# A change to a kernel

A Trainium2 kernel in raw Bass for eight cores. Each change is traced through the code before it is run; then its result is given, and at the end why.

## The inputs

From the reference program:

~~~python
kernel_name = 'mk_cond_seq_d2_seqx_r4_e12c2b'
~~~

The reference program's inputs, by name, type and shape, before any split over the cores:

~~~text
x: float32 [8, 512, 288]
cond_1152: float32 [8, 288]
L0_cond_W_qkv: float32 [288, 864]
L0_cond_b_qkv: float32 [864]
L0_cond_W_proj: float32 [288, 288]
L0_cond_b_proj: float32 [288]
L0_cond_W_fc1: float32 [288, 1152]
L0_cond_b_fc1: float32 [1152]
L0_cond_W_fc2: float32 [1152, 288]
L0_cond_b_fc2: float32 [288]
L0_cond_W_ada: float32 [288, 1728]
L0_cond_b_ada: float32 [1728]
L1_cond_ln1_w: float32 [288]
L1_cond_ln1_b: float32 [288]
L1_cond_wq: float32 [288, 288]
L1_cond_wk: float32 [288, 288]
L1_cond_wv: float32 [288, 288]
L1_cond_wo: float32 [288, 288]
L1_cond_wo_b: float32 [288]
L1_cond_ln2_w: float32 [288]
L1_cond_ln2_b: float32 [288]
L1_cond_fc1_w: float32 [288, 1152]
L1_cond_fc1_b: float32 [1152]
L1_cond_fc2_w: float32 [1152, 288]
L1_cond_fc2_b: float32 [288]
L1_cond_ada_w: float32 [288, 1728]
L1_cond_ada_b: float32 [1728]
~~~

## The kernel

This version passes the check below. Parts that the changes do not touch are left out, as marked.

~~~python
import numpy as np
import concourse.bass as bass
from concourse import mybir
from contextlib import ExitStack
F32 = mybir.dt.float32
F32R = mybir.dt.float32r
ALU = mybir.AluOpType
ACT = mybir.ActivationFunctionType
AX = mybir.AxisListType
CORES, LAYERS = 8, 2
TOK, C, HEADS = 512, 288, 16
HD = C // HEADS
FF = 4 * C
P = 128
TT = TOK // P
HALF = TOK // 2
HT = HALF // P
TAIL = C - 2 * P
CREP = 2 * P + 3 * TAIL
KT_TAIL = 3 * TAIL + 2
FT = FF // P
PAIRS = (FT + 1) // 2
HP = HEADS // 2
SIDE = 64
SLOTS = 3
Q_PARTS = (0, 0, 1)
K_PARTS = (0, 1, 0)
KS = SLOTS * HD
KM = KS + 2
QK_UNITS = (((0, 0, 6), (0, 6, 6)), ((0, 12, 4), (1, 12, 4)), ((1, 0, 6), (1, 6, 6)))
QK_RING = 2
STACKS = ((2, ((0, 0), (0, 1))), (2, ((0, 2), (1, 0))), (2, ((1, 1), (1, 2))), (1, ((0, 0), (0, 1))),
          (1, ((1, 0), (1, 1))), (0, ((0, 0), (0, 1))), (0, ((0, 2), (1, 0))), (0, ((1, 1), (1, 2))))
GROUP = 4
GROUPS = HEADS // GROUP
VW = HD + 1
VPAD = (HEADS - 1) * VW + 32
PER_PAIR = 4
PER_GROUP = 2 * GROUP
NS = 2 * GROUPS * PER_GROUP
AHEAD = 13
BLOCKS = NS // GROUP
MX_RING = 4
W_RING = 3
SCALE = float(HD) ** -0.5
EPS = (1e-6, 1e-5)
(W_QKV0, W_QKV1, W_QKV_TAIL, W_PROJ, W_PROJ_TAIL, W_FC1_0, W_FC1_1, W_FC1_TAIL,
 W_FC2_0, W_FC2_1, W_FC2_2) = range(11)
CHUNKS = 11
TAILS = (W_QKV_TAIL, W_PROJ_TAIL, W_FC1_TAIL)
GATED = {W_PROJ: 0, W_PROJ_TAIL: 0, W_FC2_0: 1, W_FC2_1: 1, W_FC2_2: 1}
FC2_TILES = {W_FC2_0: (0, 4), W_FC2_1: (4, 8), W_FC2_2: (8, 9)}
ADA_ROWS = ((0, 1), (3,), (4,))
ADA_GATE = (None, 2, 5)
def pair_heads(unit, tile, lp):
    which, first, _ = QK_UNITS[unit][tile]
    return which, first // 2 + lp
def stack_of(which, p):
    return next(e for e, (u, ab) in enumerate(STACKS) if any(pair_heads(u, *x) == (which, p) for x in ab))
def schedule():
    steps = [("ada_c",), ("ada_load", 0, 0), ("w_load", 0, 0), ("w_load", 0, 1), ("w_load", 0, 2), ("consts",),
             ("ada_load", 0, 1), ("ada_load", 0, 2), ("b2_load",),
             ("ln", 0, 0, 0), ("w_split", 0, 0), ("w_split", 0, 1), ("w_split", 0, 2),
             ("tr", 0, 0, 0), ("ada_row", 0, 0), ("ada_t", 0, 0), ("mod", 0, 0, 0), ("split", 0, 0, 0), ("ln", 0, 0, 1)]
    steps += qk_steps(0, 0) + v_steps(0, 0) + [("w_load", 0, c) for c in FIRST_LOADS]
    steps += pre_steps(0, 1)[1:] + qk_steps(0, 1)
    steps += [("ada_gate", 0, 2), ("ada_row", 0, 1), ("ada_t", 0, 1), ("ada_row", 0, 2), ("ada_t", 0, 2), ("ada_gate", 0, 5),
              ("b2_gate", 0), ("ada_load", 1, 0)]
    steps += [("w_split", 0, W_PROJ), ("w_split", 0, W_PROJ_TAIL)]
    for layer in range(LAYERS):
        at = attention_steps(layer)
        extra = {t: [] for t in range(-AHEAD, NS)}
        for off, step in first_half_rest(layer):
            extra[off].append(step)
        if layer == 0:
            for off, step in ADA_AT:
                extra[off].append(step)
            for c in range(W_PROJ):
                extra[36 + 4 * c].append(("w_load", 1, c))
                extra[42 + 4 * c].append(("w_split", 1, c))
            for c in FIRST_LOADS:
                extra[58].append(("w_load", 1, c))
        for c, at_load, at_split in LATER_WEIGHTS[layer]:
            if at_load is not None:
                extra[at_load].append(("w_load", layer, c))
            extra[at_split].append(("w_split", layer, c))
        for off, step in early_half(layer):
            extra[EARLY_AT + off].append(step)
        steps.append(("attention", layer))
        for t in range(-AHEAD, NS):
            steps += at[t] + extra[t]
        for t in range(NS, NS + 8):
            steps += at[t]
        steps.append(("attention_end", layer))
        steps += late_steps(layer)
    return steps
def layer_start(layer, chunk):
    return layer == 0 and chunk in (W_QKV0, W_QKV1)
def split_counts(layer, chunk):
    tails = sum(n in TAILS for n in range(chunk + 1))
    return (CHUNKS - len(TAILS)) * layer + chunk + 1 - tails, len(TAILS) * layer + tails
def pre_steps(layer, h):
    return [("ln", 0, layer, h), ("tr", 0, layer, h), ("mod", 0, layer, h), ("split", 0, layer, h)]
def sel_steps(layer, h, unit):
    return [("sel", layer, h, e) for e, (u, _) in enumerate(STACKS) if u == unit]
def qk_steps(layer, h):
    if h == 1:
        return [("qk", layer, h, 2), ("qk_out", layer, h, 2)] + sel_steps(layer, h, 2)
    return ([("qk", layer, h, 2), ("qk", layer, h, 1), ("qk_out", layer, h, 2)] + sel_steps(layer, h, 2)
            + [("qk_out", layer, h, 1), ("qk", layer, h, 0)] + sel_steps(layer, h, 1) + [("qk_out", layer, h, 0)]
            + sel_steps(layer, h, 0))
def first_half_rest(layer):
    at = [(-AHEAD, ("v", layer, HT)), (-AHEAD + 1, ("v_out", layer, HT)), (-AHEAD + 1, ("v", layer, HT + 1)),
          (-AHEAD + 2, ("v_out", layer, HT + 1))]
    t = -AHEAD + 3
    for u in (1, 0):
        at += [(t, ("qk", layer, 1, u)), (t + 1, ("qk_out", layer, 1, u))]
        t += 3
        for step in sel_steps(layer, 1, u):
            at.append((t, step))
            t += 2
    return at
def v_steps(layer, h):
    tiles = [HT * h + i for i in range(HT)]
    return [("v", layer, tt) for tt in tiles] + [("v_out", layer, tt) for tt in tiles]
def early_half(layer):
    at = [(0, ("tro", layer, 0)), (1, ("tro_hi", layer, 0)), (1, ("tro_lo", layer, 0)),
          (3, ("proj", layer, 0)), (4, ("proj", layer, 1)), (5, ("x1", layer, 0)), (6, ("x1", layer, 1)),
          (7, ("ln", 1, layer, 0)), (11, ("tr", 1, layer, 0)), (13, ("mod", 1, layer, 0)), (14, ("split", 1, layer, 0))]
    for u in range(PAIRS):
        at += [(16 + 2 * u, ("fc1", layer, 0, u)), (17 + 2 * u, ("fc1_out", layer, 0, u))]
    return at
def late_steps(layer):
    late = (HT, HT + 1)
    steps = [("gelu", layer, 0), ("tro", layer, 1), ("tro_hi", layer, 1), ("tro_lo", layer, 1)]
    steps += [("hsplit", layer, 0, c) for c in range(3)]
    steps += [("proj", layer, tt) for tt in late] + [("x1", layer, tt) for tt in late]
    steps += [("ln", 1, layer, 1), ("fc2", layer, 0), ("x2", layer, 0), ("tr", 1, layer, 1), ("mod", 1, layer, 1),
              ("split", 1, layer, 1), ("fc2", layer, 1), ("x2", layer, 1)]
    more = layer < LAYERS - 1
    if more:
        steps.append(("ln", 0, layer + 1, 0))
    for u in range(PAIRS + 1):
        if u < PAIRS:
            steps.append(("fc1", layer, 1, u))
        if u >= 1:
            steps.append(("fc1_out", layer, 1, u - 1))
    if more:
        steps += pre_steps(layer + 1, 0)[1:3]
    steps += [("hsplit", layer, 1, c) for c in range(3)]
    if more:
        steps += [pre_steps(layer + 1, 0)[3], ("w_split", layer + 1, W_PROJ), ("w_split", layer + 1, W_PROJ_TAIL),
                  ("w_load", layer + 1, W_FC1_1), ("w_load", layer + 1, W_FC1_TAIL)]
    if more:
        qk = qk_steps(layer + 1, 0)
        steps += [("fc2", layer, HT), ("x2", layer, HT), ("fc2", layer, HT + 1), ("x2", layer, HT + 1)]
        steps += qk[:6] + [("ln", 0, layer + 1, 1)] + qk[6:] + v_steps(layer + 1, 0)
        steps += pre_steps(layer + 1, 1)[1:] + qk_steps(layer + 1, 1)
        steps.append(("w_split", layer + 1, W_FC1_TAIL))
    else:
        steps += [("fc2", layer, tt) for tt in late] + [("x2", layer, tt) for tt in late]
    return steps
def attention_steps(layer):
    at = {t: [] for t in range(-AHEAD, NS + 8)}
    for t in range(-AHEAD, NS):
        if t >= 0:
            at[t].append(("s2", layer, t))
        s = t + AHEAD
        if s < NS:
            at[t].append(("s1", layer, s))
            if s % PER_PAIR == PER_PAIR - 1:
                m = s // PER_PAIR
                at[t + 1].append(("mx_hi", layer, m))
                at[t + 2].append(("mx_lo", layer, m))
                at[t + 3].append(("mx", layer, m))
                at[t + 4].append(("mx_out", layer, m))
    for n in range(BLOCKS):
        at[GROUP * n + 5 if n < BLOCKS - 1 else NS].append(("pv", layer, n))
        if n % 2:
            end = GROUP * n + 6 if n < BLOCKS - 1 else NS
            at[end].append(("o_out", layer, n // 2))
            at[end + 1].append(("ot", layer, n // 2))
            at[end + 2].append(("o_norm", layer, n // 2))
    return at
FIRST_LOADS = (W_PROJ, W_PROJ_TAIL, W_FC1_0)
LATER_WEIGHTS = (
    ((W_FC1_0, None, -10), (W_FC1_1, -11, -2), (W_FC1_TAIL, -11, 0), (W_FC2_0, -8, 8), (W_FC2_1, 2, 16), (W_FC2_2, 3, 24)),
    ((W_FC1_0, None, -12), (W_FC1_1, None, -8), (W_FC2_0, -10, 2), (W_FC2_1, -6, 10), (W_FC2_2, -6, 16)))
EARLY_AT = 38
ADA_AT = ((-8, ("ada_row", 1, 0)), (-7, ("ada_load", 1, 1)), (-6, ("ada_t", 1, 0)), (4, ("ada_gate", 1, 2)),
          (5, ("ada_row", 1, 1)), (6, ("ada_load", 1, 2)), (7, ("ada_t", 1, 1)), (16, ("ada_row", 1, 2)),
          (17, ("ada_gate", 1, 5)), (18, ("ada_t", 1, 2)), (19, ("b2_gate", 1)))
STEPS = schedule()
NBANK = 8
S1_BANKS, S2_BANKS, PV_BANK, LIN_BANKS = (0, 1, 2), (3, 4), 5, (6, 7)
WIDE_BANKS = (6, 7, 0, 1, 2, 3, 4)
BANK = {}
def bank_units():
    had = [0] * NBANK
    turn = {}
    def add(ring, *unit):
        n = turn.get(ring, 0)
        turn[ring] = n + 1
        b = ring[n % len(ring)]
        BANK[unit] = (b, had[b])
        had[b] += 1
    lin = WIDE_BANKS
    for s in STEPS:
        if s[0] == "attention":
            lin = LIN_BANKS
        elif s[0] == "attention_end":
            lin = WIDE_BANKS
        elif s[0] == "s1":
            add(S1_BANKS, *s)
        elif s[0] == "s2":
            add(S2_BANKS, *s)
        elif s[0] == "pv" and s[2] % 2 == 0:
            add((PV_BANK,), "pv", s[1], s[2] // 2)
        elif s[0] == "tr":
            add(lin, "tr_main", *s[1:])
            add(lin, "tr_tail", *s[1:])
        elif s[0] == "tro":
            add(lin, "tro_main", *s[1:])
            add(lin, "tro_tail", *s[1:])
        elif s[0] in ("qk", "sel", "v", "proj", "fc1", "fc2", "ot", "mx", "ada_row", "ada_t", "ada_gate"):
            add(lin, *s)
bank_units()
def two_layers(nc, x_in, cond, mask_in, ident_in, W, out):
    ctx = ExitStack()
    with ctx:
        def sb(name, shape, dt=F32):
            return ctx.enter_context(nc.sbuf_tensor(name, list(shape), dt))
        def sem(name):
            return ctx.enter_context(nc.semaphore(name))
        def sems(name, count):
            return [sem(f"{name}{n}") for n in range(count)]
        w_qkv = sb("w_qkv", (P, 5, 3 * C), F32R)
        w_proj = sb("w_proj", (P, 5, C), F32R)
        w_fc1 = sb("w_fc1", (P, 5, FF), F32R)
        w_fc2 = sb("w_fc2", (P, 2, FT, C), F32R)
        w_stage = sb("w_stage", (P, W_RING, FF))
        q_stack = sb("q_stack", (P, HP, TOK), F32R)
        k_stack = sb("k_stack", (P, HP, TOK), F32R)
        qk_hi = sb("qk_hi", (P, QK_RING, 2, HALF), F32R)
        qk_lo = sb("qk_lo", (P, QK_RING, 2, HALF), F32R)
        sel = sb("sel", (P, 2, 2, 3, P), F32R)
        v_sb = sb("v_sb", (P, TT, VPAD))
        probs = sb("probs", (P, 2, GROUP, TOK))
# ... lines 249 to 257 left out
        stats = sb("stats", (P, 2, HT, 6))
        mv = sb("mv", (P, 2, HT, 2))
        veps = sb("veps", (P, 2, HT))
        rstd = sb("rstd", (P, 2, HT))
        neghalf = sb("neghalf", (P, HT))
        mx = sb("mx", (P, MX_RING, 2, 2))
        mx_part = sb("mx_part", (P, MX_RING, 2, 2, 2), F32R)
        mx_rows = hid[0:4, 0, 0:MX_RING, :]
# ... lines 266 to 270 left out
        def ada_buf(layer, pair):
            return ada_bufs[2 if layer else pair]
# ... lines 273 to 281 left out
        ps_bank = [ctx.enter_context(nc.psum_tensor(f"ps{n}", [P, TOK], F32)) for n in range(NBANK)]
# ... lines 283 to 293 left out
        pv_half = sem("pv_half")
        osum_done, on_ready, tro_hi = sem("osum_done"), sem("on_ready"), sem("tro_hi")
        gb_done, gelu_done = sem("gb_done"), sem("gelu_done")
        hid_hi, hid_lo_dve, hid_lo_pool = sem("hid_hi"), sem("hid_lo_dve"), sem("hid_lo_pool")
        stored = sem("stored")
        def wait(eng, s, value):
            if value > 0:
                eng.wait_ge(s, value)
        def bank_to_fill(eng, *unit):
            b, n = BANK[unit]
            wait(eng, bank_free[b], n)
            return ps_bank[b], bank_done[b]
        def bank_filled(eng, *unit):
            b, n = BANK[unit]
            eng.wait_ge(bank_done[b], n + 1)
            return ps_bank[b], bank_free[b]
        def taken_out(eng, *unit):
            b, n = BANK[unit]
            eng.wait_ge(bank_free[b], n + 1)
        def qk_use(layer, h, u):
            units = [s for s in STEPS if s[0] == "qk"]
            return units.index(("qk", layer, h, u))
        def qk_unit_before(n):
            return [s for s in STEPS if s[0] == "qk"][n][1:]
        def last_stack(layer, h, u):
            return ("sel", layer, h, max(e for e, (v, _) in enumerate(STACKS) if v == u))
        def ln_before(n, layer, h):
            norms = [s[1:] for s in STEPS if s[0] == "ln"]
            at = norms.index((n, layer, h))
            return norms[at - 1] if at else None
        def pair_no(layer, m):
            return NS // PER_PAIR * layer + m
        def pv_read(eng, layer, n):
            if n % 2 == 0:
                eng.wait_ge(pv_half, BLOCKS // 2 * layer + n // 2 + 1)
            else:
                bank_filled(eng, "pv", layer, n // 2)
        def weights_ready(eng, layer, chunk):
            main, tail = split_counts(layer, chunk)
            eng.wait_ge(w_low, main)
            eng.wait_ge(w_tail, tail)
# ... lines 335 to 360 left out
        def chunk_in(layer, chunk):
            n = CHUNKS * layer + chunk
            loads = sum(len(chunk_dmas(*divmod(m, CHUNKS))) for m in range(n + 1) if m % W_RING == n % W_RING)
            return w_in[n % W_RING], 16 * loads
        def stage(layer, chunk):
            return w_stage[:, (CHUNKS * layer + chunk) % W_RING, :]
        def qkv_over(eng):
            for tt in range(TT):
                taken_out(eng, "v", 0, tt)
            for h in range(2):
                for u in range(len(QK_UNITS)):
                    taken_out(eng, "qk", 0, h, u)
        block = ctx.enter_context(nc.Block())
        @block.sync
        def _(sp):
# ... lines 376 to 378 left out
            def load_ada(layer, pair):
                cols = slice(2 * C * pair, 2 * C * (pair + 1))
                w, b, buf, landed = W[layer]["ada"], W[layer]["b_ada"], ada_buf(layer, pair), ada_in[2 if layer else pair]
                if layer == 1:
                    before = (0, 2) if pair == 0 else (1, pair - 1)
                    taken_out(sp, "ada_row", *before)
                    if ADA_GATE[before[1]] is not None:
                        taken_out(sp, "ada_gate", before[0], ADA_GATE[before[1]])
                sp.dma_start(buf[:, 0:2, :], w[0:2 * P, cols].rearrange("(k p) n -> p k n", p=P)).then_inc(landed, 16)
                sp.dma_start(buf[0:TAIL, 2, :], w[2 * P:C, cols]).then_inc(landed, 16)
                sp.dma_start(buf[TAIL:TAIL + 1, 2, :], b[cols].rearrange("(o n) -> o n", o=1)).then_inc(landed, 16)
            def load_b2(layer):
                sp.dma_start(gate_b2[:, layer, :], W[layer]["b_fc2"].rearrange("(o n) -> o n", o=1).to_broadcast([P, C])).then_inc(b2_in, 16)
            def load_chunk(layer, chunk):
                n = CHUNKS * layer + chunk
                if n >= W_RING:
                    main, tail = split_counts(*divmod(n - W_RING, CHUNKS))
                    wait(sp, w_low, main)
                    wait(sp, w_tail, tail)
                for cols, rows, src in chunk_dmas(layer, chunk):
                    dst = w_stage[rows, n % W_RING, cols]
                    if src.shape[0] > P:
                        dst, src = dst.rearrange("p (k n) -> p k n", n=C), src.rearrange("(k p) n -> p k n", p=P)
                    sp.dma_start(dst, src).then_inc(w_in[n % W_RING], 16)
            def load_x(h):
                sp.dma_start(x[:, HT * h:HT * (h + 1), :],
                             x_in[0, HALF * h:HALF * (h + 1), :].rearrange("(t p) n -> p t n", p=P)).then_inc(x_in_sem[h], 16)
# ... lines 406 to 438 left out
        def _(pe):
            mm, tr = nc.tensor.matmul, nc.tensor.transpose
            pairs = [(0, 0), (1, 1), (2, 0), (3, 1), (0, 2), (1, 3)]
            def split_products(ps, left, right):
                for i, (a, w) in enumerate(pairs):
                    mm(ps, left(a if left.acts else w), right(w if left.acts else a), start=(i == 0), stop=False)
                return mm(ps, left(4), right(4), start=False, stop=True)
            class Acts:
                def __init__(self, kind, tok):
                    self.tile, self.tok, self.acts = hact[kind], tok, True
                def __call__(self, k):
                    return self.tile[0:P if k < 4 else KT_TAIL, k, self.tok]
            class Weights:
                def __init__(self, tile, cols):
                    self.tile, self.cols, self.acts = tile, cols, False
                def __call__(self, k):
                    return self.tile[0:P if k < 4 else KT_TAIL, k, self.cols]
            def transposes(src, main, tail):
                ps, done = bank_to_fill(pe, *main)
                for f in range(2):
                    for i in range(HT):
                        last = tr(ps[:, HALF * f + P * i:HALF * f + P * (i + 1)], src[:, i, P * f:P * (f + 1)], ident[:, :])
                last.then_inc(done, 1)
                ps, done = bank_to_fill(pe, *tail)
                for i in range(HT):
                    last = tr(ps[0:3 * TAIL, P * i:P * (i + 1)], src[:, i, 2 * P:CREP], ident[:, :])
                last.then_inc(done, 1)
            pe.wait_ge(const_in, 16)
            for step in STEPS:
# ... lines 468 to 492 left out
                elif kind == "ada_t":
# ... lines 494 to 497 left out
                    for f in range(2):
                        tr(ps[:, 64 * f:64 * f + n], ada_rows[0:n, P * f:P * (f + 1)], ident[0:n, 0:n])
                    tr(ps[0:3 * TAIL, 128:128 + n], ada_rows[0:n, 2 * P:CREP], ident[0:n, 0:n]).then_inc(done, 1)
                elif kind == "tr":
                    n, layer, h = args
# ... lines 503 to 629 left out
        def _(act):
            fn = nc.scalar.activation
            gelu = (ACT.Gelu_apprx_tanh, ACT.Gelu)
            for step in STEPS:
# ... lines 634 to 677 left out
                elif kind == "qk_out":
# ... lines 679 to 685 left out
                    fn(qk_hi[0:rows, n % QK_RING, :, :].rearrange("p b n -> p (b n)"), ps[0:rows, :], ACT.Copy).then_inc(qkh_done, 1)
                elif kind == "sel" and args[2] % 2 == 0:
                    layer, h, e = args
                    u, both = STACKS[e]
                    which, p = pair_heads(u, *both[0])
                    if layer:
                        taken_out(act, "s2", layer - 1, NS - 1)
                        bank_filled(act, "s2", layer - 1, NS - 1)
                    ps, free = bank_filled(act, *step)
                    fn((q_stack, k_stack)[which][:, p:p + 2, HALF * h:HALF * (h + 1)],
# ... lines 696 to 705 left out
                elif kind == "mx_hi":
                    layer, m = args
                    no = pair_no(layer, m)
                    taken_out(act, "s1", layer, PER_PAIR * m + PER_PAIR - 1)
                    fn(mx_part[:, no % MX_RING, :, :, 0], mx[:, no % MX_RING, :, :], ACT.Copy).then_inc(mx_hi, 1)
                elif kind == "mx_out":
                    layer, m = args
                    no = pair_no(layer, m)
                    wait(act, mx_in[no % MX_RING], 32 * (no // MX_RING))
                    if layer and m == 0:
                        bank_filled(act, "fc2", layer - 1, TT - 1)
                    ps, free = bank_filled(act, "mx", layer, m)
                    fn(mx_rows[:, no % MX_RING, :], ps[0:4, 0:HALF], ACT.Copy).then_inc(free, 1)
                elif kind == "s2":
                    layer, t = args
                    n = t // GROUP
                    ps, free = bank_filled(act, *step)
                    if t % GROUP == 0:
# ... lines 724 to 727 left out
                        else:
                            taken_out(act, "ada_row", 0, n)
                            if n:
                                taken_out(act, "ada_gate", 0, 2)
                    fn(probs[:, n % 2, t % GROUP, :], ps[:, :], ACT.Exp, scale=SCALE).then_inc(free, 1)
                elif kind == "o_out":
                    layer, g = args
                    G = 2 * GROUPS * layer + g
                    ps, free = bank_filled(act, "pv", layer, g)
                    if G:
                        bank_filled(act, "ot", *divmod(G - 1, 2 * GROUPS))
                    fn(o_sb[:, :], ps[:, 0:HALF], ACT.Copy).then_inc(free, 1)
                elif kind == "tro_hi":
                    layer, h = args
                    ps, _ = bank_filled(act, "tro_main", layer, h)
                    fn(hact[1][:, 0:2, :].rearrange("p f n -> p (f n)"), ps[:, :], ACT.Copy).then_inc(tro_hi, 1)
                    ps, _ = bank_filled(act, "tro_tail", layer, h)
                    fn(hact[1][0:3 * TAIL, 4, :], ps[0:3 * TAIL, 0:HALF], ACT.Copy).then_inc(tro_hi, 1)
                elif kind == "fc1_out":
                    layer, h, u = args
                    H = 2 * layer + h
                    if u == 0:
# ... lines 750 to 752 left out
                        else:
                            taken_out(act, "ada_row", 1, 2)
                            taken_out(act, "ada_gate", 1, 5)
                    ps, free = bank_filled(act, "fc1", layer, h, u)
                    size = HALF * (min(2 * u + 2, FT) - 2 * u)
                    fn(uf[:, TOK * u:TOK * u + size], ps[:, 0:size], gelu[layer] if h else ACT.Copy).then_inc(free, 1)
                elif kind == "gelu" and args[1] == 0:
                    layer, h = args
                    for u in range(PAIRS):
                        taken_out(act, "fc1", layer, h, u)
                    for c in range(3):
                        part = uf[:, 3 * HALF * c:3 * HALF * (c + 1)]
                        fn(part, part, gelu[layer]).then_inc(gelu_done, 1)
        @block.vector
        def _(dve):
            v = nc.vector
            v.memset(csil[:, :, :], 0.0).then_inc(zeroed, 1)
            v.memset(ln_wb[:, :, :], 0.0).then_inc(zeroed, 1)
            v.memset(neghalf[:, :], -0.5)
            v.memset(mod_a[:, :, :, :], 0.0)
            v.memset(mod_b[:, :, :, :], 0.0)
            v.memset(hact[0][96:P, 4, :].bitcast(F32), 1.0)
            v.memset(hact[1][96:P, 4, :].bitcast(F32), 1.0)
            v.memset(v_sb[:, :, :], 0.0).then_inc(v_ones, 1)
            dve.wait_ge(v_ones, 1)
            def norm(n, layer, h):
                H = 2 * layer + h
                st, avg, src = stats[:, n, :, :], mv[:, n, :, :], x[:, HT * h:HT * (h + 1), :]
                if n == 1:
                    for tt in range(HT * h, HT * (h + 1)):
                        taken_out(dve, "proj", layer, tt)
                elif layer == 0:
                    dve.wait_ge(x_in_sem[h], 16)
                else:
                    for tt in range(HT * h, HT * (h + 1)):
                        taken_out(dve, "fc2", layer - 1, tt)
                for i in range(HT):
                    last = v.bn_stats(st[:, i, :], src[:, i, :])
                last.then_inc(ln_step[n], 1)
                dve.wait_ge(ln_step[n], 3 * H + 1)
                for i in range(HT):
                    last = v.bn_aggr(avg[:, i, :], st[:, i, :])
                last.then_inc(ln_step[n], 1)
                dve.wait_ge(ln_step[n], 3 * H + 2)
                v.tensor_scalar(veps[:, n, :], avg[:, :, 1], EPS[layer], None, ALU.add).then_inc(ln_step[n], 1)
                dve.wait_ge(rstd_done[n], H + 1)
                before = ln_before(n, layer, h)
                if before:
                    bank_filled(dve, "tr_tail", *before)
                for i in range(HT):
                    v.tensor_scalar(xn[:, i, 0:2 * P], src[:, i, 0:2 * P], avg[:, i, 0:1], rstd[:, n, i:i + 1], ALU.subtract, ALU.mult)
                    last = v.tensor_scalar(xn[:, i, 2 * P:CREP].rearrange("p (r n) -> p r n", n=TAIL),
                                           src[:, i, None, 2 * P:C].to_broadcast([P, 3, TAIL]),
                                           avg[:, i, 0:1], rstd[:, n, i:i + 1], ALU.subtract, ALU.mult)
                last.then_inc(xn_ready[n], 1)
            for step in STEPS:
                kind, args = step[0], step[1:]
                if kind == "ada_c":
                    dve.wait_ge(cond_exp, 1)
                    v.tensor_scalar(csil[:, 2, :], csil[:, 1, :], 1.0, None, ALU.add).then_inc(cond_step, 1)
                    dve.wait_ge(cond_step, 1)
                    v.reciprocal(csil[:, 1, :], csil[:, 2, :]).then_inc(cond_step, 1)
                    dve.wait_ge(cond_step, 2)
                    v.tensor_tensor(csil[:, 3, :], csil[:, 0, :], csil[:, 1, :], ALU.mult).then_inc(cond_step, 1)
# ... lines 817 to 820 left out
                    v.memset(v_sb[:, :, 0:HEADS * VW].rearrange("p t (h d) -> p t h d", d=VW)[:, :, :, HD:VW], 1.0).then_inc(v_ones, 1)
                elif kind == "ada_t":
                    layer, pair = args
                    ps, free = bank_filled(dve, *step)
# ... lines 825 to 832 left out
                    if layer == 1 and pair != 1:
                        norm_of = pair // 2
                        taken_out(dve, "ada_t", layer, pair)
                        dve.wait_ge(ln_in, 16 * 16)
                        a, b = mod_a[:, layer, norm_of, :], mod_b[:, layer, norm_of, :]
# ... lines 838 to 841 left out
                        v.tensor_tensor(a, a, ln_wb[:, 2 * norm_of, :], ALU.mult).then_inc(ada_step, 1)
                elif kind == "w_split" and args[1] in TAILS:
                    layer, chunk = args
                    dve.wait_ge(*chunk_in(layer, chunk))
# ... lines 846 to 849 left out
                    dst, cols = {W_QKV_TAIL: (w_qkv, 3 * C), W_PROJ_TAIL: (w_proj, C), W_FC1_TAIL: (w_fc1, FF)}[chunk]
                    k = split_counts(layer, chunk)[1]
                    raw = stage(layer, chunk)[0:rows, 0:cols]
                    if layer and chunk == W_QKV_TAIL:
                        qkv_over(dve)
                    if layer and chunk == W_FC1_TAIL:
                        taken_out(dve, "fc1", 0, 1, PAIRS - 1)
                    if chunk in GATED:
                        dve.wait_ge(gate_ready, layer + 1)
                        v.tensor_tensor(raw, raw, gate[0:rows, layer, 0, :], ALU.mult).then_inc(w_tail_step, 1)
                        dve.wait_ge(w_tail_step, 4 * layer + 2)
                    if rows < KT_TAIL:
                        v.memset(dst[3 * TAIL:KT_TAIL, 4, 0:cols].bitcast(F32), 0.0)
                    v.tensor_copy(dst[0:rows, 4, 0:cols], raw).then_inc(w_tail_step, 1)
                    dve.wait_ge(w_tail_step, 4 * layer + (1, 3, 4)[TAILS.index(chunk)])
                    stacked = dst[0:rows, 4, 0:cols]
                    v.scalar_tensor_tensor(out=stacked, in0=stacked.bitcast(F32), scalar=lomask[0:rows, 0:1], in1=raw,
                                           op0=ALU.mult, op1=ALU.add).then_inc(w_tail, 1)
                elif kind == "ln":
                    norm(*args)
                elif kind == "split":
                    n, layer, h = args
                    H = 2 * layer + h
                    taken_out(dve, "tr_main", *args)
                    taken_out(dve, "tr_tail", *args)
                    if n == 0 and H:
                        before = divmod(H - 1, 2)
                        for tt in range(HT * before[1], HT * (before[1] + 1)):
                            bank_filled(dve, "v", before[0], tt)
                        for u in range(len(QK_UNITS)):
                            bank_filled(dve, "qk", *before, u)
                    tile, whole, r = hact[n], hf, 3 * TAIL
                    v.tensor_copy(tile[:, 0:2, :], whole[:, 0:2, :]).then_inc(hi_done[n], 1)
                    v.tensor_copy(tile[0:r, 4, :], whole[0:r, 2, :]).then_inc(hi_done[n], 1)
                    dve.wait_ge(hi_done[n], 2 * H + 1)
                    v.tensor_tensor(tile[:, 2:4, :], whole[:, 0:2, :], tile[:, 0:2, :].bitcast(F32), ALU.subtract).then_inc(lo_done[n], 1)
                    dve.wait_ge(hi_done[n], 2 * H + 2)
                    mid = tile[TAIL:2 * TAIL, 4, :]
                    v.tensor_tensor(mid, whole[TAIL:2 * TAIL, 2, :], mid.bitcast(F32), ALU.subtract).then_inc(lo_done[n], 1)
                elif kind == "qk_out":
                    layer, h, u = args
                    n = qk_use(layer, h, u)
                    rows = HD * QK_UNITS[u][0][2]
                    ps, free = bank_filled(dve, "qk", layer, h, u)
                    dve.wait_ge(qkh_done, n + 1)
                    v.tensor_tensor(qk_lo[0:rows, n % QK_RING, :, :].rearrange("p b n -> p (b n)"), ps[0:rows, :],
                                    qk_hi[0:rows, n % QK_RING, :, :].rearrange("p b n -> p (b n)").bitcast(F32),
                                    ALU.subtract).then_inc(free, 1)
                elif kind == "sel" and args[2] % 2:
                    layer, h, e = args
                    u, both = STACKS[e]
                    which, p = pair_heads(u, *both[0])
                    if layer:
                        bank_filled(dve, "s2", layer - 1, NS - 1)
                    ps, free = bank_filled(dve, *step)
                    v.tensor_copy((q_stack, k_stack)[which][:, p:p + 2, HALF * h:HALF * (h + 1)],
                                  ps[:, :].rearrange("p (b n) -> p b n", b=2)).then_inc(free, 1)
                elif kind == "s1":
                    layer, s = args
                    m, qt, i = s // PER_PAIR, s // 2 % 2, s % 2
                    no = pair_no(layer, m)
                    ps, free = bank_filled(dve, *step)
                    if s % PER_PAIR == 0:
                        wait(dve, mx_lo, no - MX_RING + 1)
                    v.tensor_reduce(mx[:, no % MX_RING, qt, i:i + 1], ps[:, :], AX.X, ALU.max, negate=True).then_inc(free, 1)
                elif kind == "mx_lo":
                    layer, m = args
                    no = pair_no(layer, m)
                    r = no % MX_RING
                    taken_out(dve, "s1", layer, PER_PAIR * m + PER_PAIR - 1)
                    dve.wait_ge(mx_hi, no + 1)
                    v.tensor_tensor(mx_part[:, r, :, :, 1], mx[:, r, :, :], mx_part[:, r, :, :, 0].bitcast(F32),
                                    ALU.subtract).then_inc(mx_lo, 1)
                elif kind == "o_norm":
                    layer, g = args
                    G, gg = 2 * GROUPS * layer + g, g % GROUPS
                    ps, free = bank_filled(dve, "ot", layer, g)
                    o = ps[:, 0:HALF].rearrange("p (t h c) -> p t h c", t=HT, c=32)
                    if G:
                        taken_out(dve, "ot", *divmod(G - 1, 2 * GROUPS))
                    v.reciprocal(osum[:, :, :, :], o[:, :, :, HD:HD + 1]).then_inc(osum_done, 1)
                    dve.wait_ge(osum_done, G + 1)
# ... lines 932 to 936 left out
                    if gg == GROUPS - 1:
                        taken_out(dve, "ot", layer, g)
                        v.tensor_copy(on[:, :, C:CREP].rearrange("p t (a n) -> p t a n", n=TAIL),
                                      on[:, :, None, 2 * P:C].to_broadcast([P, HT, 2, TAIL])).then_inc(on_ready, 1)
                elif kind == "tro_lo":
                    layer, h = args
                    H = 2 * layer + h
                    ps, free = bank_filled(dve, "tro_main", layer, h)
                    dve.wait_ge(tro_hi, 2 * H + 1)
                    v.tensor_tensor(hact[1][:, 2:4, :].rearrange("p f n -> p (f n)"), ps[:, :],
                                    hact[1][:, 0:2, :].rearrange("p f n -> p (f n)").bitcast(F32), ALU.subtract).then_inc(free, 1)
                    ps, free = bank_filled(dve, "tro_tail", layer, h)
                    dve.wait_ge(tro_hi, 2 * H + 2)
                    mid = hact[1][TAIL:2 * TAIL, 4, :]
                    v.tensor_tensor(mid, ps[TAIL:2 * TAIL, 0:HALF], mid.bitcast(F32), ALU.subtract).then_inc(free, 1)
                elif kind in ("x1", "x2"):
                    layer, tt = args
                    if kind == "x2":
                        dve.wait_ge(gb_done, 2 * layer + tt // HT + 1)
                    ps, free = bank_filled(dve, "proj" if kind == "x1" else "fc2", layer, tt)
                    v.tensor_tensor(x[:, tt, :], x[:, tt, :], ps[:, 0:C], ALU.add).then_inc(free, 1)
                elif kind == "hsplit":
                    layer, h, c = args
                    H = 2 * layer + h
                    if h == 0:
                        dve.wait_ge(gelu_done, 3 * layer + c + 1)
                        bank_filled(dve, "s2", layer, NS - 1)
                    else:
                        for u in range(3 * c // 2, (3 * c + 2) // 2 + 1):
                            taken_out(dve, "fc1", layer, h, u)
                    part = uf[:, 3 * HALF * c:3 * HALF * (c + 1)].rearrange("p (f n) -> p f n", n=HALF)
                    high, low = (hid[:, a, 3 * c:3 * c + 3, :] for a in range(2))
# ... lines 969 to 973 left out
        def _(pool):
            g = nc.gpsimd
            g.memset(qk_hi[:, :, :, :].bitcast(F32), 1.0)
            g.memset(qk_lo[:, :, :, :].bitcast(F32), 0.0).then_inc(qk_ones, 1)
            g.memset(sel[:, :, :, :, :].bitcast(F32), 0.0).then_inc(sel_step, 1)
            pool.wait_ge(sel_step, 1)
            pool.wait_ge(const_in, 16)
            ident_pairs = ident[:, 0:6 * HD].rearrange("p (l i d) -> p l i d", l=3, i=2)
            for which, parts in enumerate((Q_PARTS, K_PARTS)):
                for slot, part in enumerate(parts):
                    last = g.tensor_copy(sel[:, which, part, :, :].rearrange("p l (i c) -> p l i c", c=SIDE)[:, :, :, HD * slot:HD * (slot + 1)],
                                         ident_pairs)
            g.tensor_copy(sel[:, 1, 0, :, :].rearrange("p l (i c) -> p l i c", c=SIDE)[:, :, :, KS:KM],
                          ident[:, None, None, P - 1:P].to_broadcast([P, 3, 2, 2])).then_inc(sel_set, 1)
            for step in STEPS:
                kind, args = step[0], step[1:]
                if kind == "b2_gate":
                    layer = args[0]
                    taken_out(pool, "ada_gate", layer, 2)
                    taken_out(pool, "ada_gate", layer, 5)
                    pool.wait_ge(b2_in, 32)
                    g.tensor_tensor(gate_b2[:, layer, :], gate_b2[:, layer, :], gate[:, layer, 1, :], ALU.mult).then_inc(gate_ready, 1)
                elif kind == "w_split" and args[1] not in TAILS:
                    layer, chunk = args
                    main = split_counts(layer, chunk)[0]
# ... lines 999 to 1002 left out
                    if layer and chunk == W_PROJ:
                        taken_out(pool, "proj", 0, TT - 1)
                    if layer and chunk == W_FC1_0:
                        taken_out(pool, "fc1", 0, 1, PAIRS - 1)
                    if layer and chunk == W_FC2_0:
                        taken_out(pool, "fc2", 0, TT - 1)
                    if chunk in FC2_TILES:
                        f0, f1 = FC2_TILES[chunk]
                        raw = raw[:, 0:(f1 - f0) * C].rearrange("p (f n) -> p f n", n=C)
                        high, low = (w_fc2[:, a, f0:f1, :] for a in range(2))
                    elif chunk == W_PROJ:
                        raw = raw[:, 0:2 * C].rearrange("p (f n) -> p f n", n=C)
                        high, low = w_proj[:, 0:2, :], w_proj[:, 2:4, :]
                    else:
                        dst, cols = (w_qkv, 3 * C) if chunk in (W_QKV0, W_QKV1) else (w_fc1, FF)
                        k = chunk in (W_QKV1, W_FC1_1)
                        raw = raw[:, 0:cols]
                        high, low = dst[:, int(k), :], dst[:, 2 + k, :]
                    if chunk in GATED:
                        pool.wait_ge(gate_ready, layer + 1)
                        gates = gate[:, layer, GATED[chunk]:GATED[chunk] + 1, :].to_broadcast(list(raw.shape))
                        g.tensor_tensor(raw, raw, gates, ALU.mult).then_inc(w_gated, 1)
                        pool.wait_ge(w_gated, 4 * layer + (W_PROJ, W_FC2_0, W_FC2_1, W_FC2_2).index(chunk) + 1)
                    if not layer_start(layer, chunk):
                        g.tensor_copy(high, raw).then_inc(w_high, 1)
                    pool.wait_ge(w_high, main)
                    g.tensor_tensor(low, raw, high.bitcast(F32), ALU.subtract).then_inc(w_low, 1)
                elif kind == "ln":
                    n, layer, h = args
                    pool.wait_ge(ln_step[n], 3 * (2 * layer + h + 1))
                    g.tensor_tensor(rstd[:, n, :], veps[:, n, :], neghalf[:, :], ALU.pow).then_inc(rstd_done[n], 1)
                elif kind == "split" and args[0] == 1:
                    n, layer, h = args
                    pool.wait_ge(xn_ready[1], 2 * layer + h + 1)
                    pool.wait_ge(gate_ready, layer + 1)
                    half = x[:, HT * h:HT * (h + 1), :]
                    g.tensor_tensor(half, half, gate_b2[:, layer:layer + 1, :].to_broadcast([P, HT, C]), ALU.add).then_inc(gb_done, 1)
                elif kind == "hsplit" and args[2] == 1:
                    layer, h, c = args
                    pool.wait_ge(hid_hi, 3 * (2 * layer + h) + c + 1)
                    part = uf[:, 3 * HALF * c:3 * HALF * (c + 1)].rearrange("p (f n) -> p f n", n=HALF)
                    high, low = (hid[:, a, 3 * c:3 * c + 3, :] for a in range(2))
                    g.tensor_tensor(low, part, high.bitcast(F32), ALU.subtract).then_inc(hid_lo_pool, 1)
_INS = ['x', 'cond_1152', 'L0_cond_W_qkv', 'L0_cond_b_qkv', 'L0_cond_W_proj', 'L0_cond_b_proj', 'L0_cond_W_fc1',
        'L0_cond_b_fc1', 'L0_cond_W_fc2', 'L0_cond_b_fc2', 'L0_cond_W_ada', 'L0_cond_b_ada', 'L1_cond_ln1_w',
        'L1_cond_ln1_b', 'L1_cond_wq', 'L1_cond_wk', 'L1_cond_wv', 'L1_cond_wo', 'L1_cond_wo_b', 'L1_cond_ln2_w',
        'L1_cond_ln2_b', 'L1_cond_fc1_w', 'L1_cond_fc1_b', 'L1_cond_fc2_w', 'L1_cond_fc2_b', 'L1_cond_ada_w',
        'L1_cond_ada_b']
def kernel(**inputs):
# ... lines 1052 to 1057 left out
    def give(name, a, split=False):
        for core, arrays in enumerate(cores):
            arrays[name] = _np.ascontiguousarray(a[core:core + 1] if split else a)
        shape, kind = cores[0][name].shape, _mybir.dt.from_np(cores[0][name].dtype)
        ap[name] = nc.dram_tensor(name, shape, kind, kind="ExternalInput").ap()
    for name in _INS:
        give(name, _np.asarray(inputs[name]), split=name in ("x", "cond_1152"))
    give("ident_const", _np.eye(P, dtype=_np.float32))
    low_rows = _np.zeros((P, 1), _np.float32)
# ... lines 1067 to 1069 left out
    out = nc.dram_tensor("out_dram", (1, TOK, C), _mybir.dt.float32, kind="ExternalOutput").ap()
    a, b = "L0_cond_", "L1_cond_"
    weights = (
        dict(qkv=[ap[a + "W_qkv"]], b_qkv=ap[a + "b_qkv"], proj=ap[a + "W_proj"], b_proj=ap[a + "b_proj"],
             fc1=ap[a + "W_fc1"], b_fc1=ap[a + "b_fc1"], fc2=ap[a + "W_fc2"], b_fc2=ap[a + "b_fc2"],
             ada=ap[a + "W_ada"], b_ada=ap[a + "b_ada"], ln=[]),
        dict(qkv=[ap[b + "wq"], ap[b + "wk"], ap[b + "wv"]], b_qkv=None, proj=ap[b + "wo"], b_proj=ap[b + "wo_b"],
             fc1=ap[b + "fc1_w"], b_fc1=ap[b + "fc1_b"], fc2=ap[b + "fc2_w"], b_fc2=ap[b + "fc2_b"],
             ada=ap[b + "ada_w"], b_ada=ap[b + "ada_b"],
             ln=[ap[b + n] for n in ("ln1_w", "ln1_b", "ln2_w", "ln2_b")]),
    )
    two_layers(nc, ap["x"], ap["cond_1152"], ap["low_rows_const"], ap["ident_const"], weights, out)
# ... lines 1082 to 1084 left out
~~~

## The check

Each version is built for the chip and then run in the instruction-level simulator with its race detector on. The run must end, and the outputs must be finite and agree with the reference within bounds. A version can fail by a data race, a semaphore race, a deadlock, NaN or inf, wrong values, a read of memory that it has not written, or a refusal by the build. The simulator fills memory that was never written with NaN and refuses most reads of bytes that still belong to an earlier tile. The race detector takes semaphore waits and drains, with what follows from them, as order. Queue order serves between TensorE's matmuls and transposes, except in the row-tile case below; on another engine it does not order a compute instruction's write after an earlier compute instruction's read, whatever the distance. It also counts as data races, when nothing orders them, two engines on one PSUM bank and 32-partition quadrant, reads included; two matmuls from different row tiles of one tiling mode into one bank and quadrant; and two Pool instructions in which different Q7 cores both read or both write the same 16 partitions, the cores being counted from each operand's start partition. A wait on an engine's compute instruction covers its earlier compute instructions. Most reads of SBUF or PSUM bytes last written under another tensor's name are refused, padding included.

## Change 1, to the kernel above

~~~diff
--- before.py
+++ after.py
@@ -60,8 +60,8 @@
 def schedule():
     steps = [("ada_c",), ("ada_load", 0, 0), ("w_load", 0, 0), ("w_load", 0, 1), ("w_load", 0, 2), ("consts",),
              ("ada_load", 0, 1), ("ada_load", 0, 2), ("b2_load",),
-             ("ln", 0, 0, 0), ("w_split", 0, 0), ("w_split", 0, 1), ("w_split", 0, 2),
-             ("tr", 0, 0, 0), ("ada_row", 0, 0), ("ada_t", 0, 0), ("mod", 0, 0, 0), ("split", 0, 0, 0), ("ln", 0, 0, 1)]
+             ("ln_stats", 0, 0, 0), ("ln", 0, 0, 0), ("w_split", 0, 0), ("w_split", 0, 1), ("w_split", 0, 2),
+             ("tr", 0, 0, 0), ("ada_row", 0, 0), ("ada_t", 0, 0), ("mod", 0, 0, 0), ("split", 0, 0, 0), ("ln_stats", 0, 0, 1), ("ln", 0, 0, 1)]
     steps += qk_steps(0, 0) + v_steps(0, 0) + [("w_load", 0, c) for c in FIRST_LOADS]
     steps += pre_steps(0, 1)[1:] + qk_steps(0, 1)
     steps += [("ada_gate", 0, 2), ("ada_row", 0, 1), ("ada_t", 0, 1), ("ada_row", 0, 2), ("ada_t", 0, 2), ("ada_gate", 0, 5),
@@ -124,22 +124,23 @@
     tiles = [HT * h + i for i in range(HT)]
     return [("v", layer, tt) for tt in tiles] + [("v_out", layer, tt) for tt in tiles]
 def early_half(layer):
-    at = [(0, ("tro", layer, 0)), (1, ("tro_hi", layer, 0)), (1, ("tro_lo", layer, 0)),
-          (3, ("proj", layer, 0)), (4, ("proj", layer, 1)), (5, ("x1", layer, 0)), (6, ("x1", layer, 1)),
-          (7, ("ln", 1, layer, 0)), (11, ("tr", 1, layer, 0)), (13, ("mod", 1, layer, 0)), (14, ("split", 1, layer, 0))]
+    at = [(0, ("tro", layer, 0)), (1, ("tro_hi", layer, 0)), (2, ("tro_lo", layer, 0)),
+          (4, ("proj", layer, 0)), (6, ("proj", layer, 1)), (6, ("x1", layer, 0)), (8, ("x1", layer, 1)),
+          (9, ("ln_stats", 1, layer, 0)), (11, ("ln", 1, layer, 0)), (13, ("tr", 1, layer, 0)), (14, ("mod", 1, layer, 0)),
+          (16, ("split", 1, layer, 0))]
     for u in range(PAIRS):
-        at += [(16 + 2 * u, ("fc1", layer, 0, u)), (17 + 2 * u, ("fc1_out", layer, 0, u))]
+        at += [(18 + 2 * u, ("fc1", layer, 0, u)), (19 + 2 * u, ("fc1_out", layer, 0, u))]
     return at
 def late_steps(layer):
     late = (HT, HT + 1)
     steps = [("gelu", layer, 0), ("tro", layer, 1), ("tro_hi", layer, 1), ("tro_lo", layer, 1)]
     steps += [("hsplit", layer, 0, c) for c in range(3)]
     steps += [("proj", layer, tt) for tt in late] + [("x1", layer, tt) for tt in late]
-    steps += [("ln", 1, layer, 1), ("fc2", layer, 0), ("x2", layer, 0), ("tr", 1, layer, 1), ("mod", 1, layer, 1),
+    steps += [("ln_stats", 1, layer, 1), ("ln", 1, layer, 1), ("fc2", layer, 0), ("x2", layer, 0), ("tr", 1, layer, 1), ("mod", 1, layer, 1),
               ("split", 1, layer, 1), ("fc2", layer, 1), ("x2", layer, 1)]
     more = layer < LAYERS - 1
     if more:
-        steps.append(("ln", 0, layer + 1, 0))
+        steps += [("ln_stats", 0, layer + 1, 0), ("ln", 0, layer + 1, 0)]
     for u in range(PAIRS + 1):
         if u < PAIRS:
             steps.append(("fc1", layer, 1, u))
@@ -154,7 +155,7 @@
     if more:
         qk = qk_steps(layer + 1, 0)
         steps += [("fc2", layer, HT), ("x2", layer, HT), ("fc2", layer, HT + 1), ("x2", layer, HT + 1)]
-        steps += qk[:6] + [("ln", 0, layer + 1, 1)] + qk[6:] + v_steps(layer + 1, 0)
+        steps += qk[:6] + [("ln_stats", 0, layer + 1, 1), ("ln", 0, layer + 1, 1)] + qk[6:] + v_steps(layer + 1, 0)
         steps += pre_steps(layer + 1, 1)[1:] + qk_steps(layer + 1, 1)
         steps.append(("w_split", layer + 1, W_FC1_TAIL))
     else:
@@ -186,7 +187,7 @@
 LATER_WEIGHTS = (
     ((W_FC1_0, None, -10), (W_FC1_1, -11, -2), (W_FC1_TAIL, -11, 0), (W_FC2_0, -8, 8), (W_FC2_1, 2, 16), (W_FC2_2, 3, 24)),
     ((W_FC1_0, None, -12), (W_FC1_1, None, -8), (W_FC2_0, -10, 2), (W_FC2_1, -6, 10), (W_FC2_2, -6, 16)))
-EARLY_AT = 38
+EARLY_AT = 35
 ADA_AT = ((-8, ("ada_row", 1, 0)), (-7, ("ada_load", 1, 1)), (-6, ("ada_t", 1, 0)), (4, ("ada_gate", 1, 2)),
           (5, ("ada_row", 1, 1)), (6, ("ada_load", 1, 2)), (7, ("ada_t", 1, 1)), (16, ("ada_row", 1, 2)),
           (17, ("ada_gate", 1, 5)), (18, ("ada_t", 1, 2)), (19, ("b2_gate", 1)))
@@ -210,9 +211,9 @@
             lin = LIN_BANKS
         elif s[0] == "attention_end":
             lin = WIDE_BANKS
-        elif s[0] == "s1":
+        elif s[0] in ("s1", "ot"):
             add(S1_BANKS, *s)
-        elif s[0] == "s2":
+        elif s[0] in ("s2", "mx"):
             add(S2_BANKS, *s)
         elif s[0] == "pv" and s[2] % 2 == 0:
             add((PV_BANK,), "pv", s[1], s[2] // 2)
@@ -222,7 +223,7 @@
         elif s[0] == "tro":
             add(lin, "tro_main", *s[1:])
             add(lin, "tro_tail", *s[1:])
-        elif s[0] in ("qk", "sel", "v", "proj", "fc1", "fc2", "ot", "mx", "ada_row", "ada_t", "ada_gate"):
+        elif s[0] in ("qk", "sel", "v", "proj", "fc1", "fc2", "ada_row", "ada_t", "ada_gate"):
             add(lin, *s)
 bank_units()
 def two_layers(nc, x_in, cond, mask_in, ident_in, W, out):
@@ -775,7 +776,7 @@
             v.memset(hact[1][96:P, 4, :].bitcast(F32), 1.0)
             v.memset(v_sb[:, :, :], 0.0).then_inc(v_ones, 1)
             dve.wait_ge(v_ones, 1)
-            def norm(n, layer, h):
+            def norm_stats(n, layer, h):
                 H = 2 * layer + h
                 st, avg, src = stats[:, n, :, :], mv[:, n, :, :], x[:, HT * h:HT * (h + 1), :]
                 if n == 1:
@@ -795,6 +796,9 @@
                 last.then_inc(ln_step[n], 1)
                 dve.wait_ge(ln_step[n], 3 * H + 2)
                 v.tensor_scalar(veps[:, n, :], avg[:, :, 1], EPS[layer], None, ALU.add).then_inc(ln_step[n], 1)
+            def norm(n, layer, h):
+                H = 2 * layer + h
+                avg, src = mv[:, n, :, :], x[:, HT * h:HT * (h + 1), :]
                 dve.wait_ge(rstd_done[n], H + 1)
                 before = ln_before(n, layer, h)
                 if before:
@@ -865,6 +869,8 @@
                     stacked = dst[0:rows, 4, 0:cols]
                     v.scalar_tensor_tensor(out=stacked, in0=stacked.bitcast(F32), scalar=lomask[0:rows, 0:1], in1=raw,
                                            op0=ALU.mult, op1=ALU.add).then_inc(w_tail, 1)
+                elif kind == "ln_stats":
+                    norm_stats(*args)
                 elif kind == "ln":
                     norm(*args)
                 elif kind == "split":
@@ -1027,7 +1033,7 @@
                         g.tensor_copy(high, raw).then_inc(w_high, 1)
                     pool.wait_ge(w_high, main)
                     g.tensor_tensor(low, raw, high.bitcast(F32), ALU.subtract).then_inc(w_low, 1)
-                elif kind == "ln":
+                elif kind == "ln_stats":
                     n, layer, h = args
                     pool.wait_ge(ln_step[n], 3 * (2 * layer + h + 1))
                     g.tensor_tensor(rstd[:, n, :], veps[:, n, :], neghalf[:, :], ALU.pow).then_inc(rstd_done[n], 1)
~~~

### Trace

1. The diff, hunk by hunk.
 - `schedule`: a new step `ln_stats` stands before each of the two opening `ln` steps.
 - `early_half`: offsets change (`tro_lo` 1→2, `proj` 3,4→4,6, `x1` 5,6→6,8, `ln` 7→11 with `ln_stats` at 9, `tr` 11→13, `mod` 13→14, `split` 14→16, `fc1` +2).
 - `late_steps`: `ln_stats` before three more `ln` steps.
 - `EARLY_AT`: 38→35.
 - `bank_units`: `ot` moves from the `lin` ring to `S1_BANKS` (0,1,2), `mx` from `lin` to `S2_BANKS` (3,4).
 - DVE: `norm` is cut into `norm_stats` (stats, mv, veps, `ln_step`) and `norm` (rstd, xn), with dispatch for both.
 - Pool: the `rstd` pow now runs at `ln_stats`.

2. Is every `ln` paired with an `ln_stats`? The `ln` steps are (0,0,0), (0,0,1), early (1,l,0), late (1,l,1), (0,l+1,0) and (0,l+1,1). Each has its partner directly before it or, in the early half, two offsets before. `pre_steps` still begins with `ln`, and its uses take `[1:]`, `[1:3]` and `[3]`, so no unpaired `ln` comes from it. `ln_before` searches kind `"ln"`, which still exists. The pairing is complete.

3. Does the split of `norm` lose an order? `norm` waits `rstd_done[n] >= H + 1`. The Pool raises that after `pool.wait_ge(ln_step[n], 3 * (2 * layer + h + 1))`, which is 3H+3, the count after `veps`. So the `avg` read in `norm` follows `bn_aggr` both by the earlier wait on 3H+2 and through the Pool. For the next H, `bn_stats` overwrites `stats`, whose earlier reader `bn_aggr` was covered by the 3H+2 wait. The next `bn_aggr` overwrites `mv` after a wait on its own `bn_stats` count, and that wait covers the DVE instructions before it, the `norm` reads included. The Pool's next `rstd` write waits on a DVE count that comes after those reads too. The `xn` write keeps its `tr_tail` wait. In the early half, DVE steps between offsets 9 and 11 touch other names. This hunk holds.

4. Does `mx` in the S2 ring stall? Take s = 4m+3 and t = s-13. `mx(m)` is placed in `at[t+3]` before `s2(t+3)`, since it is appended in an earlier trip; `mx_out` stands in `at[t+4]` before `s2(t+4)`. Suppose `s2(t+2)` has bank a; then `mx` has b, `s2(t+3)` has a, and `s2(t+4)` has b. PE's `s2(t+4)` needs the release from `mx_out`. On ACT `mx_out` comes before its own `s2(t+4)`, so ACT gets there without that matmul. No cycle arises.

5. Does `ot` in the S1 ring stall? With n = 7: `pv` at 4·7+5 = 33, `o_out` at 34, `ot(3)` at 35, `o_norm(3)` at 36. In `at[35]` the order is `s2(35)`, `s1(48)`, then `ot(3)`. The following S1 users are `s1(49)` at 36, `s1(50)` at 37, `s1(51)` at 38; with three banks `s1(51)` is the one to reuse `ot(3)`'s bank. Its release is in `o_norm(3)` at step 36, so the ring itself does not close a cycle. The bank `ot(3)` takes was last used by `s1(46)`, drained by the DVE at 33.

6. Does `EARLY_AT = 35` fit the loop end? PAIRS is 5, so the last `fc1_out` offset is 19+8 = 27, at 62, below NS = 64. All indices exist.

7. Does `tro` at 35 still come after its input? `early_half` has `(0, ("tro", layer, 0))`, so it lands in `extra[35]`, and `steps += at[t] + extra[t]` puts it after all of `at[35]` and before all of `at[36]`. `tro(layer, 0)` transposes the first half's normalised attention output, all four head groups, g = 0..3. The last is written on the DVE at `o_norm(3)`, where `gg == GROUPS - 1` (3 == 3), and that is also where the printed code raises `on_ready`: `.then_inc(on_ready, 1)`. That step is at `at[end + 2]` with end = 34, hence 36. Before the change `tro` stood at 38, two steps later than `o_norm(3)`. Now it stands one step earlier.

8. Can the DVE reach `o_norm(3)` while PE is held at `tro`? The list `at[36]` is built by the first loop (`mx_lo`, `s2(36)`, `s1(49)` because 36+13 = 49 < 64), and only afterwards does the second loop append `o_norm(3)`. So on the DVE `s1(49)` precedes `o_norm(3)`. The DVE's `s1` does `ps, free = bank_filled(dve, *step)`, that is `eng.wait_ge(bank_done[b], n + 1)` for the matmul of `s1(49)`. PE walks the same `STEPS`, and its `s1(49)` is after `tro(layer, 0)`.
   - PE: held at `tro` for `on_ready`, before `s1(49)`.
   - DVE: held at `s1(49)` for PE, before `o_norm(3)`.
   
   That is a closed cycle. Earlier groups do not raise `on_ready` in the printed lines, and the count belonging to layer 0, half 0 is the first one, so no leftover value frees PE.

9. What is unseen: PE's `tro` branch lies in lines left out, as do five lines within `o_norm`. PE must order its read of `on` after the DVE's write, and the printed semaphore for that has its only visible increment, and the `tro` data its last producer, in or behind `o_norm(3)`. A wait on the release of `ot(3)` would also follow that step, since `o_norm` is its reader. Without any such wait PE would read `on` before it is written, which would be a race; but `tro` at 38 alone did not fix that order across engines, so a wait must be there.

10. Remaining offsets, briefly. `tro_lo` at 2 follows `tro_hi` at 1. `proj(1)` at 6 is listed before `x1(0)` at 6, on different engines, with `x1(0)` needing `proj(0)` at 4. `ln_stats` at 9 follows `x1(1)` at 8, `tr` at 13 follows `ln` at 11, and `split` at 16 precedes `fc1` at 18. Those are in producer-first order.

11. Weighing: the normalisation split and both bank moves hold as far as printed. The move of `EARLY_AT` to 35 puts PE's `tro` before the DVE's last `o_norm`, with `s1(49)` between them in the wrong direction. It happens already in layer 0 on every schedule, because both queues issue in program order. The forecast is that PE and DVE wait for each other around step 35/36 of the first attention and the run never ends. The small remainder is the unseen PE branch, which could turn it into a data race.

Verdict before the run: it deadlocks (chance of passing: 4 in 100).

### Result

The version deadlocked.

~~~text
DeadlockException: Deadlock detected!
simulate(): machine quiescent with 9 timeline(s) still parked — deadlock:
  Core 0: DVE waits for PE, PE waits for DVE.
  Core 0: DVE is stuck at I-4112 (TensorReduce, kernel.py:920): bank_done2 (Sem102) is 21 and must be >= 22. PE I-1077 (Matmult, kernel.py:545) would add 1, but comes 9 instructions after I-1065, where PE is stuck; 37 more instructions would add to it.
  Core 0: PE is stuck at I-1065 (EventSemaphore, just before kernel.py:461): on_ready (Sem164) is 0 and must be >= 1. DVE I-4119 (TensorCopy, kernel.py:945) would add 1, but comes 4 instructions after I-4112, where DVE is stuck; 3 more instructions would add to it.
  Core 0: SP is stuck at I-177 (DMACopy, kernel.py:432): bank_free3 (Sem111) is 28 and must be >= 29. ACT I-3269 (Activation, kernel.py:719) would add 1, but comes 6 instructions after I-3259, where ACT is stuck; 62 more instructions would add to it.
  Core 0: PL is stuck at I-4840 (TensorTensor, kernel.py:1039): ln_step1 (Sem144) is 0 and must be >= 3. DVE I-4163 (BNStats, kernel.py:791) would add 1, but comes 31 instructions after I-4112, where DVE is stuck; 11 more instructions would add to it.
  Core 0: ACT is stuck at I-3259 (EventSemaphore, just before kernel.py:733): bank_done4 (Sem104) is 27 and must be >= 28. PE I-1075 (Matmult, kernel.py:565) would add 1, but come
~~~

## Trying a fix

Steps 7 and 8 found this fault: PE's wait for on_ready (0, must be 1) is in tro(0, 0) at 35, and DVE's wait for bank_done2 (21, must be 22) is s1(49), ahead of o_norm(3). Offset 36 puts tro behind both; 37 would put the last fc1_out at 64, outside extra.

~~~diff
--- before.py
+++ after.py
@@ -188,5 +188,5 @@
     ((W_FC1_0, None, -10), (W_FC1_1, -11, -2), (W_FC1_TAIL, -11, 0), (W_FC2_0, -8, 8), (W_FC2_1, 2, 16), (W_FC2_2, 3, 24)),
     ((W_FC1_0, None, -12), (W_FC1_1, None, -8), (W_FC2_0, -10, 2), (W_FC2_1, -6, 10), (W_FC2_2, -6, 16)))
-EARLY_AT = 35
+EARLY_AT = 36
 ADA_AT = ((-8, ("ada_row", 1, 0)), (-7, ("ada_load", 1, 1)), (-6, ("ada_t", 1, 0)), (4, ("ada_gate", 1, 2)),
           (5, ("ada_row", 1, 1)), (6, ("ada_load", 1, 2)), (7, ("ada_t", 1, 1)), (16, ("ada_row", 1, 2)),
~~~

All of at[36], with s1(49) and then o_norm(3), now precedes tro in extra[36], so PE issues s1(49) before it waits for on_ready. The last fc1_out lands at 36 + 27 = 63, inside NS = 64. The two-bank ring still alternates with each reader before reuse. Left as risks are the unprinted branches and a fault in the new ot or mx rings hidden behind the early stop; both look smaller than the evidence for the repair. Chance of passing: 88 in 100.

The patched version passed the check.

The pass confirms that one slot cures the fault; it was not run on a chip. The patch adds no wait and keeps the norm split, both bank moves and the spread offsets. It gives up one slot of the earlier start: `tro` stands at 36 instead of 38 in the kernel before the change. Moving only `tro` to offset 1 in `early_half`, before `tro_hi`, is another place, not run.

## Why change 1 failed

The rule comes from the code and the message: each engine walks `STEPS` in order and stops at a wait, so a consumer's wait is safe only if the producer's engine can reach the producing instruction without anything that the waiting engine issues after that wait. Here the DVE had to pass `s1(49)` before `o_norm(3)`, and PE issues the matmul of `s1(49)` only after `tro`. A consumer listed before its producer is not a deadlock by itself. Before the change `EARLY_AT = 38` put `tro` two slots behind `o_norm(3)`.

A chip would hang too (not run): the waits are real semaphores, and the Trainium skill's page on debugging hangs names an unsatisfiable set of waits as a usual cause.

The trace in hindsight. The forecast was right, and by the real cause. Steps 7 and 8 decided it. Recounting the offsets, the ring positions and the end at 62 bears out steps 4 to 8.

Step 9 rested on left-out lines: it inferred that "a wait must be there" in PE's `tro` branch. The message settles this, as PE is stuck on `on_ready`, so the race alternative of steps 9 and 11 does not arise. The deadlock falls in layer 0, as step 11 expected.

Steps 3 to 5 cleared the norm split and the `ot` and `mx` moves. The patched version keeps all three and passes.

To carry over. When a constant moves a consumer's step in one shared schedule, recompute where its producer's last step falls, including the order inside one time slot. If the consumer's engine waits there, check whether the producer's engine first needs something the waiting engine issues later.
